# A change to a kernel

A Trainium2 kernel in raw Bass. Each change is traced through the code before it is run; then its result is given, and at the end why.

## The inputs

From the reference program:

~~~python
kernel_name = 'mk_conv_preact_d2_conv_nchw384_r2_e15f68'
~~~

The reference program's inputs, by name, type and shape:

~~~text
x: float32 [16, 192, 32, 32]
L0_conv_in_proj_w: float32 [844, 192]
L0_conv_conv_w: float32 [448, 1, 3, 3]
L0_conv_conv_b: float32 [448]
L0_conv_dt_bias: float32 [12]
L0_conv_A_log: float32 [12]
L0_conv_D: float32 [12]
L0_conv_norm_w: float32 [384]
L0_conv_norm_b: float32 [384]
L0_conv_out_proj_w: float32 [192, 384]
L1_conv_W_proj: float32 [416, 192]
L1_conv_b_proj: float32 [416]
L1_conv_A_log: float32 [192, 16]
L1_conv_D: float32 [192]
L1_conv_dt_bias: float32 [192]
L1_conv_W_out: float32 [192, 192]
L1_conv_b_out: float32 [192]
~~~

## The kernel

This version passes the check below. Parts that the changes do not touch are left out, as marked.

~~~python
from contextlib import ExitStack
import concourse.bass as bass
from concourse import mybir
ALU = mybir.AluOpType
ACT = mybir.ActivationFunctionType
F32 = mybir.dt.float32
BF16 = mybir.dt.bfloat16
AX_X = mybir.AxisListType.X
P = 128
B, C, H, W = 16, 192, 32, 32
L = H * W
Q = 128
NCH = L // Q
CB_ = C - P
GROUP = 6
GEPS = 1e-5
LEPS = 1e-5
DI = 384
NS = 32
NH = 12
HD = 32
XM = DI // P
CONVD = DI + 2 * NS
PROJ0 = 2 * DI + 2 * NS + NH
BC0, DT0 = 2 * DI, 2 * DI + 2 * NS
HPB = 4
NRB = NH // HPB
MASKED = -1e30
S1 = 16
PROJ1 = 2 * C + 2 * S1
BLK = 32
SG = P // BLK
NG = S1 // SG
NB = C // BLK
WB = P // BLK
HALF = L // 2
CPH = HALF // Q
HU = NG * NB
UNITS = 2 * HU
SLOTS = UNITS
FILLS = 8
FILL_AT = (0, 0, 1, 1, 1, 1, 2, 2)
FILL_COPY_AT = (0, 0, 1, 1, 2, 2, 3, 3)
CONV_ORDER = (0, 3, 1, 2)
CONV_AT = (3, 5, 7, 10)
IM_AT = (2, 3, 4, 7)
IM_FILLS = (2, 6, 4, 8)
CONV_BANKS = ((6, 7), (4, 5), (6, 7), (4, 5))
BC_CONV = 1
PW = W + 1
TAPW = 6
IML = (H + 2) * PW + 1
IMB = (H // 2 + 2) * PW + 1
STAGE = IML + 2
BSTAGE = IMB + 2
SSD_AT = 13
SSD_LAST = 9
PRE_AT = SSD_AT + 2 * (NCH - 1) + SSD_LAST
P1_AT = (4, 5, 6, 7)
EARLY_AT = 41
END_AT = (38, 10)
END_STEPS = 4
COL_DB, COL_D, COL_BC = C, 2 * P, 2 * C
WCOLS = 2 * C + 2 * S1
PIECE = (0, 2)
MID = 1
P1_PIECES = ("dA", "BC", "xA", "xdB")
P1_TILES = [(what, h) for what in P1_PIECES for h in range(2)]
BIAS = {"dA": 0, "xdB": 1, "xA": 2, "BC": 3}
K_D2, K_BC, K_XA, K_X2, K_MID = 2, 3, 5, 6, 8
K_ALL = len(P1_TILES)
BC_STORE_AT, MID_STORE_AT, LAST_STORE_AT = 5, 6, 8
OUT_AT = 19
SLOTS_DU, DRING, WRING, HRING, CRING = 4, 3, 2, 3, 6
LEAD = 3
BATCH = 2
BATCHES = UNITS // BATCH
HALF_BATCHES = HU // BATCH
WIDE = NG * WB
WIDE_BATCHES = WIDE // BATCH
def unit(i):
    p = i % HU
    if p < WIDE:
        return p // WB, p % WB
    return (p - WIDE) // (NB - WB), WB + (p - WIDE) % (NB - WB)
def last_of_group(i0, g):
    return i0 + WIDE + (NB - WB) * (g + 1) - 1
def block_load(i):
    return i // HU * NB + unit(i)[1]
FRONT_UNITS = 9
def decay_bank(i):
    if i < FRONT_UNITS:
        return (0, 1, None)[i % 3]
    if i >= 38:
        return i % 2
    return 6 + i % 2 if 31 <= i < 36 else None
DECAY_HOME = [(8 if i < FRONT_UNITS else i % DRING + 8) if decay_bank(i) is None else decay_bank(i) for i in range(UNITS)]
DECAY_BEFORE = [max((j for j in range(i - UNITS, i) if DECAY_HOME[j % UNITS] == DECAY_HOME[i])) for i in range(UNITS)]
LOADS = 2 * NB
FIRST_USE = [min(i for i in range(UNITS) if block_load(i) == j) for j in range(LOADS)]
LAST_USE = [max(i for i in range(UNITS) if block_load(i) == j) for j in range(LOADS)]
class Signal:
    def __init__(self, sem, per_image):
        self.sem, self.per_image = sem, per_image
    def at(self, n, k):
        return n * self.per_image + k
class Steps:
    def __init__(self, eng, raised, n):
        self.eng, self.raised, self.n, self.done = eng, raised, n, 0
    def __call__(self, ins):
        self.done += 1
        ins.then_inc(self.raised.sem, 1)
        self.eng.wait_ge(self.raised.sem, self.raised.at(self.n, self.done))
def build(nc, scratch, x_d, inw_d, cw_d, cb_d, dtb_d, alog0_d, d0_d, nw_d, nb_d, outw_d,
          wp_d, bp_d, alog1_d, d1_d, dtb1_d, wo_d, bo_d, out_d):
    with ExitStack() as ctx:
        def sb(name, shape, dt=F32):
            return ctx.enter_context(nc.sbuf_tensor(name, shape, dt))
        def sem(name):
            return ctx.enter_context(nc.semaphore(name))
        def sig(name, per_image):
            return Signal(sem(name), per_image)
        bank = [ctx.enter_context(nc.psum_tensor(f"bank{i}", [P, 512], F32)) for i in range(8)]
        B_GATE, B_OUT, B_YSUM = 0, 1, 2
        B_XY, B_CBT, B_STATE = 3, 4, 5
        B_LAST = ((6, 7), (0, 1))
        FILL_BANKS = (3, 4, 5)
        B_CSUM, B_DT = 3, 5
        ROW_BANKS = (6, 6, 7)
# ... lines 130 to 152 left out
        dtb = sb("dtb", [P, 1])
        dtt = sb("dtt", [P, HALF])
# ... lines 155 to 199 left out
        at = [0]
        def part(n):
            at[0] += n
            return ssd[:, at[0] - n:at[0]]
# ... lines 204 to 219 left out
        def decay_of(i):
            return dec[:, DECAY_HOME[i] - 8, :] if DECAY_HOME[i] >= 8 else bank[DECAY_HOME[i]][:, :]
# ... lines 222 to 224 left out
        bc_d = nc.dram_tensor("bc_rows", (2, S1, 2, HALF), F32, kind="Internal").ap()
        hst = sb("hst", [P, HRING, HALF])
        carry = sb("carry", [P, HU])
# ... lines 228 to 249 left out
        fill_ps = sig("fill_ps", FILLS)
        fill_copied = sig("fill_copied", FILLS)
        dtt_ready = sig("dtt_ready", 2)
# ... lines 253 to 307 left out
        scanned = sig("scanned", UNITS)
        carried = sig("carried", HU)
# ... lines 310 to 312 left out
        x1_ps = sig("x1_ps", 4)
# ... lines 314 to 322 left out
        def bc(ap, shape):
            return ap.to_broadcast(shape)
        def chunk_at(s, stage):
            c, odd = divmod(s - SSD_AT - stage, 2)
            return c if not odd and 0 <= c < NCH else -1
        def passes(eng, run):
            run(-1, 1, False, False, True, True)
            run(0, 0, True, False, True, True)
            with eng.Fori(0, (B - 4) // 2) as i:
                run(2 * i + 1, 1, True, True, True, True)
                run(2 * i + 2, 0, True, True, True, True)
            run(B - 3, 1, True, True, True, True)
            run(B - 2, 0, True, True, True, False)
            run(B - 1, 1, True, True, False, False)
            run(B, 0, False, True, False, False)
# ... lines 338 to 378 left out
        def _(sp):
            n = [0]
            def load(dst, src):
                sp.dma_start(dst, src, allow_slow_non_contiguous=True).then_inc(s_wload, 16)
                n[0] += 1
            def load_x(k):
                sp.dma_start(xa[:, :], x_d[k, 0:P, :]).then_inc(x_loaded.sem, 16)
                for h in range(2):
                    sp.dma_start(xb[h * CB_:(h + 1) * CB_, :], x_d[k, P:C, h * HALF:(h + 1) * HALF]).then_inc(x_loaded.sem, 16)
# ... lines 388 to 421 left out
            def column(dst, src):
                load(dst, src.rearrange("(p a) -> p a", a=1))
# ... lines 424 to 433 left out
            def keep(par, which, src, piece, done):
                if piece == MID:
                    for h in range(2):
                        sp.dma_start(kept[par, h, P:C, which, :],
                                     src[h * CB_:(h + 1) * CB_, MID, :]).then_inc(done.sem, 16)
                else:
                    h = piece // 2
                    sp.dma_start(kept[par, h, 0:P, which, :], src[:, piece, :]).then_inc(done.sem, 16)
            def keep_rows(h):
                for w in range(2):
                    sp.dma_start(bc_d[h, :, w, :], bcm[w * S1:(w + 1) * S1, h, :]).then_inc(kept_bc.sem, 16)
            def read_block(j, par):
                hf, k = divmod(j, NB)
                src = kept[par, hf, k * BLK:(k + 1) * BLK, :, :].rearrange("d k t -> d (k t)").unsqueeze(1)
                dst = durep[:, j % SLOTS_DU, :, :].rearrange("p k t -> p (k t)")
                sp.dma_start(dst, bc(src, [BLK, SG, 2 * HALF])).then_inc(du_read[j % SLOTS_DU].sem, 16)
            def read_rows(hf, g):
                src = bc_d[hf, SG * g:SG * (g + 1), :, :].rearrange("n w t -> n (w t)").unsqueeze(0)
                dst = bcrep[:, g, :, :].rearrange("p w t -> p (w t)")
                sp.dma_start(dst, bc(src, [BLK, SG, 2 * HALF])).then_inc(bc_read[g].sem, 16)
            def reads(b, s, par, prev):
# ... lines 455 to 460 left out
                if s == 1:
                    if prev:
                        sp.wait_ge(scanned.sem, scanned.at(b - 1, LAST_USE[LOADS - 2] + 1))
                    read_block(2, par)
                    read_rows(0, 1)
                if s == 2:
                    if prev:
                        sp.wait_ge(scanned.sem, scanned.at(b - 1, LAST_USE[LOADS - 1] + 1))
                    read_block(3, par)
                    if prev:
                        sp.wait_ge(hc_ready.sem, hc_ready.at(b - 1, last_of_group(HU, 2) + 1))
                    read_rows(0, 2)
                if s == 3:
                    if prev:
                        sp.wait_ge(hc_ready.sem, hc_ready.at(b - 1, last_of_group(HU, 3) + 1))
                    read_rows(0, 3)
                for j in range(SLOTS_DU, LOADS):
                    free = LAST_USE[j - SLOTS_DU]
                    if s == free + LEAD:
                        sp.wait_ge(scanned.sem, scanned.at(b, free + 1))
                        read_block(j, par)
                for g in range(NG):
# ... lines 483 to 500 left out
            def traffic(b, par, scan, end, first, load_next):
# ... lines 502 to 526 left out
                if first:
                    sp.wait_ge(u1_first.sem, u1_first.at(b + 1, 1))
                    keep(1 - par, 1, u1, 0, kept_first)
                    if scan:
                        sp.wait_ge(hc_ready.sem, hc_ready.at(b, last_of_group(HU, 0) + 1))
                    keep(1 - par, 0, delta, 0, kept_first)
                    sp.wait_ge(p1_copied.sem, p1_copied.at(b + 1, K_BC))
# ... lines 534 to 545 left out
        def _(pool):
            done = [0]
            def made_before(ins):
                done[0] += 1
                ins.then_inc(s_pool, 1)
                pool.wait_ge(s_pool, done[0])
# ... lines 552 to 554 left out
            made_before(nc.gpsimd.memset(dtt[:, :], 0.0))
            nc.gpsimd.memset(boc[:, :], 0.0).then_inc(s_const, 1)
            pool.wait_ge(s_const, 1)
            for t in (ident, identb, maskneg):
# ... lines 559 to 576 left out
            for t, off in ((ga[:, :], 0), (gb[0:CB_, :], P)):
# ... lines 578 to 580 left out
                made_before(nc.gpsimd.affine_select(out=v, in_=v, compare_op=ALU.is_ge, fill=0.0,
                                                    base=GROUP - 1 - off,
                                                    pattern=[[GROUP, 43], [0, GROUP]], channel_multiplier=-1))
            nc.gpsimd.memset(carry[:, :], 0.0).then_inc(s_const, 1)
            pool.wait_ge(s_const, 2)
            pool.wait_ge(s_prep, PREPS)
            def group_rstd(n, g):
                pool.wait_ge(gve_ready.sem, gve_ready.at(n, g + 1))
                nc.gpsimd.tensor_tensor(gr[:, :], gv[:, :], neghalf[:, :], ALU.pow).then_inc(grstd_ready.sem, 1)
            def scaled_x(n, c):
                pool.wait_ge(xt_copied.sem, xt_copied.at(n, c + 1))
                if c == 0:
                    pool.wait_ge(wend_ready.sem, wend_ready.at(n, 1))
                if c >= 2:
                    pool.wait_ge(state_ps.sem, state_ps.at(n, c - 1))
                nc.gpsimd.tensor_tensor(xw[:, c % 2, :].rearrange("p (h d) -> p h d", d=HD),
                                        xtok[:, c % 2, 0:DI].rearrange("p (h d) -> p h d", d=HD),
                                        bc(wend[:, c, :].unsqueeze(2), [P, NH, HD]), ALU.mult).then_inc(xw_ready.sem, 1)
            def layer_rstd(n, c):
                pool.wait_ge(lve_ready.sem, lve_ready.at(n, c + 1))
                k = slice(c % 2, c % 2 + 1)
                nc.gpsimd.tensor_tensor(lrs[:, k], lve[:, k], neghalf[:, 0:1], ALU.pow).then_inc(lrs_ready.sem, 1)
                pool.wait_ge(lrs_ready.sem, lrs_ready.at(n, c + 1))
                nc.gpsimd.tensor_tensor(lmr[:, k], lnm[:, k], lrs[:, k], ALU.mult).then_inc(lmr_ready.sem, 1)
            def first_block(n, s):
                c = chunk_at(s, 5)
                if c >= 0:
                    layer_rstd(n, c)
                c = chunk_at(s, 1)
                if c >= 0:
                    if c < NCH - 1:
                        scaled_x(n, c)
                if s == PRE_AT + 3:
                    group_rstd(n, 1)
            def second_half(n, s, par):
                for piece in (MID, 2):
                    if s == piece + 1:
                        pool.wait_ge(delta_ready.sem, delta_ready.at(n, piece + 1))
                        pool.wait_ge(p1_copied.sem, p1_copied.at(n, (K_MID, K_X2)[piece - 1]))
                        nc.gpsimd.tensor_tensor(u1[:, piece, :], delta[:, piece, :], xcm[:, piece, :], ALU.mult).then_inc(u1_later.sem, 1)
            def states_by_c(n, i, prev):
                hf, (g, k) = i // HU, unit(i)
                pool.wait_ge(scanned.sem, scanned.at(n, i + 1))
                if k == 0:
                    pool.wait_ge(bc_read[g].sem, bc_read[g].at(n, 16 * (hf + 1)))
                if i == last_of_group(0, 0):
                    pool.wait_ge(kept_bc.sem, kept_bc.at(n, 16 * 4))
                if i >= CRING or prev:
                    pool.wait_ge(y_sum_ps.sem, y_sum_ps.at(n, (i - CRING) // BATCH + 1))
                nc.gpsimd.tensor_tensor(hc[:, i % CRING, :], hst[:, i % HRING, :], bcrep[:, g, 1, :],
                                        ALU.mult).then_inc(hc_ready.sem, 1)
            def run(b, par, scan, end, first, more):
                for s in range(SLOTS if scan or first else 2):
                    if s < 2:
                        if end:
                            states_by_c(b - 1, UNITS - 2 + s, False)
                    elif scan:
                        states_by_c(b, s - 2, end)
                    if scan:
                        second_half(b, s, par)
                    if first:
                        first_block(b + 1, s)
                    if more and s == EARLY_AT + 4:
                        group_rstd(b + 2, 0)
            group_rstd(0, 0)
            passes(pool, run)
        @block.scalar
        def _(act):
            nc.scalar.preload_act_table_set(EXP_LN)
            act.wait_ge(s_const, 2)
            for j, (_, n, kn, outs) in enumerate(jobs):
                act.wait_ge(s_wps, j + 1)
                for dst, s, w in outs:
                    src = bank[j % 8][0:kn, s:s + w]
                    nc.scalar.copy(dst, src).then_inc(s_wev, 1)
            act.wait_ge(s_wload, 16 * NLOADS)
            nc.scalar.activation(aneg0[:, :], aneg0[:, :], ACT.Exp).then_inc(s_wev, 1)
            nc.scalar.activation(aneg1[:, :], aneg1[:, :], ACT.Exp).then_inc(s_wev, 1)
            nc.scalar.copy(ga[:, P + CB_:2 * P], ga[:, P:P + CB_]).then_inc(s_wev, 1)
            nc.scalar.copy(gb[0:CB_, P + CB_:2 * P], gb[0:CB_, P:P + CB_]).then_inc(s_wev, 1)
            act.wait_ge(s_wev, copies[-1] + 4)
            nc.scalar.copy(gb[CB_:P, 0:2 * P], gb[0:CB_, 0:2 * P]).then_inc(s_wev, 1)
            act.wait_ge(s_prep, PREPS)
            def staged(t, r0):
                return t[:, r0 * PW + 1:r0 * PW + 1 + 16 * PW].rearrange("p (r w) -> p r w", w=PW)[:, :, 0:W]
            def copy_conv(n, u):
                m = CONV_ORDER[u]
# ... lines 668 to 683 left out
            def copy_fill(n, k):
                ps = bank[FILL_BANKS[k % 3]]
                act.wait_ge(fill_ps.sem, fill_ps.at(n, k + 1))
                m, h = FILL_TILES[k]
                by_row = ps[:, :].rearrange("p (r w) -> p r w", w=W)
                if m == XM:
# ... lines 690 to 692 left out
                    r, other = 17 * PW + 1, bank[FILL_BANKS[(k - 1) % 3]]
                    nc.scalar.copy(bcst[1][0:2 * NS, 1:W + 1], other[0:2 * NS, HALF - W:HALF]).then_inc(fill_copied.sem, 1)
                    ins = nc.scalar.copy(bcst[0][0:2 * NS, r:r + W], ps[0:2 * NS, 0:W])
                else:
# ... lines 697 to 700 left out
            def exp_rows(n, c, r):
                act.wait_ge(row_ps.sem, row_ps.at(n, NRB * c + r + 1))
                if r == 0 and c == 0:
                    act.wait_ge(ncs_ready.sem, ncs_ready.at(n, 1))
                if r == 0 and c >= 2:
                    act.wait_ge(y_ps.sem, y_ps.at(n, c - 1))
                for k in range(HPB):
                    h = HPB * r + k
                    ins = nc.scalar.activation(att[:, c % 2, h, :], bank[ROW_BANKS[r]][:, k * Q:(k + 1) * Q], ACT.Exp,
                                               bias=ncs[:, c, h:h + 1])
                ins.then_inc(row_exp.sem, 1)
            def first_block(n, s, step, par, last, again):
# ... lines 713 to 751 left out
                if c >= 0:
                    exp_rows(n, c, 0)
                    act.wait_ge(xt_ps.sem, xt_ps.at(n, c + 1))
                    if c >= 2:
                        act.wait_ge(xw_ready.sem, xw_ready.at(n, c - 1))
                        act.wait_ge(state_ps.sem, state_ps.at(n, c - 1))
                    nc.scalar.copy(xtok[:, c % 2, :], bank[B_XY][:, :]).then_inc(xt_copied.sem, 1)
                c = chunk_at(s, 5)
                if c >= 0:
# ... lines 761 to 786 left out
            def softplus_parts(n, h, step):
                cc = slice(h, h + 1)
                act.wait_ge(p1_copied.sem, p1_copied.at(n, (1, K_MID, K_D2)[h]))
                act.wait_ge(y_ps.sem, y_ps.at(n, NCH))
                step(nc.scalar.activation(sp_e[:, cc, :], delta[:, cc, :], ACT.Abs))
                nc.scalar.activation(sp_e[:, cc, :], sp_e[:, cc, :], ACT.Exp, scale=-1.0).then_inc(spe_ready.sem, 1)
                act.wait_ge(spe_ready.sem, spe_ready.at(n, h + 1))
                nc.scalar.activation(sp_l[:, cc, :], sp_e[:, cc, :], ACT.Ln, bias=1.0).then_inc(spl_ready.sem, 1)
            def second_half(n, s, par, step):
                if s == 0:
                    softplus_parts(n, MID, step)
                if s == 1:
                    softplus_parts(n, 2, step)
            def decay(n, i, prev, first):
                (g, k), j = unit(i), block_load(i)
                if i == FIRST_USE[j]:
                    read = du_read[j % SLOTS_DU]
                    act.wait_ge(read.sem, read.at(n, 16 * (j // SLOTS_DU + 1)))
                free = DECAY_BEFORE[i]
                if free >= 0 or prev:
                    act.wait_ge(scanned.sem, scanned.at(n, free + 1))
                if first and i == 31:
                    act.wait_ge(row_exp.sem, row_exp.at(n + 1, NRB * NCH))
                if first and i == 38:
                    act.wait_ge(gated.sem, gated.at(n + 1, NCH))
                if first and i == 39:
                    act.wait_ge(x1_ready.sem, x1_ready.at(n + 1, 2 * NCH))
                nc.scalar.activation(decay_of(i), durep[:, j % SLOTS_DU, 0, :], ACT.Exp,
                                     scale=aneg1[:, g * NB + k:g * NB + k + 1]).then_inc(decay_ready.sem, 1)
            def keep_carry(n, i):
                act.wait_ge(scanned.sem, scanned.at(n, i + 1))
                nc.scalar.copy(carry[:, i:i + 1], hst[:, i % HRING, HALF - 1:HALF]).then_inc(carried.sem, 1)
            def copy_wide(n, hf):
                act.wait_ge(y_sum_ps.sem, y_sum_ps.at(n, HALF_BATCHES * hf + WIDE_BATCHES))
                nc.scalar.copy(y1a[:, :], bank[B_YSUM][:, :]).then_inc(y1_copied.sem, 1)
            def copy_rest(n, hf):
                r = slice(hf * CB_, (hf + 1) * CB_)
                act.wait_ge(y_sum_ps.sem, y_sum_ps.at(n, HALF_BATCHES * (hf + 1)))
                nc.scalar.copy(y1b[r, :], bank[B_YSUM][r, :]).then_inc(y1_copied.sem, 1)
            def finish(n, s, h, par):
                j = s - END_AT[h]
                t = slice(h * HALF, (h + 1) * HALF)
                if j == 1:
                    act.wait_ge(o1_ps.sem, o1_ps.at(n, 2 * h + 1))
                    nc.scalar.activation(x1a[par][:, t], bank[B_LAST[h][0]][:, :], ACT.Identity,
                                         bias=boc[:, 0:1]).then_inc(out_ready.sem, 1)
                if j == 3:
                    act.wait_ge(o1_ps.sem, o1_ps.at(n, 2 * h + 2))
                    r = slice(h * CB_, (h + 1) * CB_)
                    nc.scalar.activation(x1b[par][r, :], bank[B_LAST[h][1]][r, :], ACT.Identity,
                                         bias=boc[r, 1:2]).then_inc(out_ready.sem, 1)
            def run(b, par, scan, end, first, more):
                step = Steps(act, act_steps, b + 1)
                mid_step = Steps(act, act_mid_steps, b)
                for s in range(SLOTS if scan or first else END_AT[1] + END_STEPS):
                    if scan:
                        for i in (0, 1) if s == 0 else (s + 1,) if s + 1 < UNITS else ():
                            decay(b, i, end, first)
                        if 2 <= s < HU + 2:
                            keep_carry(b, s - 2)
                    if scan:
                        second_half(b, s, par, mid_step)
                    if first:
                        first_block(b + 1, s, step, 1 - par, scan, end)
                    if scan:
                        for hf in range(2):
                            if s == hf * HU + BATCH * WIDE_BATCHES + 2:
                                copy_wide(b, hf)
                        if s == HU + 2:
                            copy_rest(b, 0)
                    if end:
                        if s == 2:
                            copy_rest(b - 1, 1)
                        finish(b - 1, s, 1, 1 - par)
                    if scan:
                        finish(b, s, 0, par)
                assert not first or step.done == ACT_STEPS, step.done
            passes(act, run)
        @block.vector
        def _(dve):
            dve.wait_ge(s_const, 2)
            nc.vector.tensor_reduce(sel[:, :], ident[:, :].rearrange("p (c n) -> p c n", n=SG), AX_X, ALU.add).then_inc(s_prep, 1)
            nc.vector.tensor_reduce(eye, ident[:, :].rearrange("p (g c) -> p c g", c=BLK), AX_X, ALU.add).then_inc(s_prep, 1)
            dve.wait_ge(s_wload, 16 * NLOADS)
            dve.wait_ge(s_prep, 2)
# ... lines 872 to 880 left out
            dve.wait_ge(s_wev, copies[-1] + 5)
            nc.vector.tensor_scalar(gb[:, 0:2 * P], gb[:, 0:2 * P], 0.5, None, ALU.mult).then_inc(s_prep, 1)
            nc.vector.tensor_tensor(p1b[:, 0:2], p1b[:, 0:2], p1b[:, 4:6], ALU.add).then_inc(s_prep, 1)
            nc.vector.tensor_scalar(diag1a[:, :], ident[:, :], d1c[:, 0:1], None, ALU.mult).then_inc(s_prep, 1)
            nc.vector.tensor_scalar(diag1b[:, :], ident[:, :], d1c[:, 1:2], None, ALU.mult).then_inc(s_prep, 1)
            nc.vector.tensor_scalar(aneg0[:, :], aneg0[:, :], -1.0, None, ALU.mult).then_inc(s_prep, 1)
            nc.vector.tensor_scalar(aneg1[:, :], aneg1[:, :], -1.0, None, ALU.mult).then_inc(s_prep, 1)
            dve.wait_ge(s_prep, PREPS)
            def channel_stats(t, k, h):
                return nc.vector.bn_stats(st[:, k, h, :], t[:, h * HALF:(h + 1) * HALF])
            def channel_moments():
                nc.vector.memset(spare[:, :], 0.0)
                nc.vector.bn_aggr(mv[:, 0, :], st[:, 0, :, :].rearrange("p a s -> p (a s)")).then_inc(stats_ready.sem, 1)
                nc.vector.bn_aggr(mv[:, 1, :], st[:, 1, 0, :]).then_inc(stats_ready.sem, 1)
            def group_deviation(n, g, step):
                dve.wait_ge(gmean_ps.sem, gmean_ps.at(n, g + 1))
                step(nc.vector.tensor_scalar(gm[:, :], bank[4 - g][:, 0:2], 1.0 / GROUP, None, ALU.mult))
                step(nc.vector.tensor_tensor(gd[:, :], mv[:, :, 0], gm[:, :], ALU.subtract))
                step(nc.vector.tensor_tensor(gd[:, :], gd[:, :], gd[:, :], ALU.mult))
                nc.vector.tensor_tensor(gq[:, :], gd[:, :], mv[:, :, 1], ALU.add).then_inc(gdev_ready.sem, 1)
            def group_variance(n, g):
                dve.wait_ge(gvar_ps.sem, gvar_ps.at(n, g + 1))
                nc.vector.tensor_scalar(gv[:, :], bank[4][:, 2:4], 1.0 / GROUP, GEPS, ALU.mult, ALU.add).then_inc(gve_ready.sem, 1)
            def normalise_groups(n, g, ta, tb):
                dve.wait_ge(grstd_ready.sem, grstd_ready.at(n, g + 1))
                nc.vector.tensor_scalar(xna[:, :], ta, gm[:, 0:1], gr[:, 0:1], ALU.subtract, ALU.mult).then_inc(xn_ready.sem, 1)
                nc.vector.tensor_scalar(xnb[:, :], tb, gm[:, 1:2], gr[:, 1:2], ALU.subtract, ALU.mult).then_inc(xn_ready.sem, 1)
            def softplus(v, e, l, u, out, step):
                step(nc.vector.tensor_scalar(u, e, 1.0, None, ALU.add))
                step(nc.vector.scalar_tensor_tensor(u, u, -1.0, e, ALU.add, ALU.subtract))
                step(nc.vector.tensor_tensor(u, l, u, ALU.subtract))
                return nc.vector.scalar_tensor_tensor(out, v, 0.0, u, ALU.max, ALU.add)
            def carry_state(n, c, step):
                sv = state[0:NS, :].rearrange("p (h d) -> p h d", d=HD)
                dve.wait_ge(state_ps.sem, state_ps.at(n, c + 1))
                if c == 0:
                    nc.vector.tensor_copy(state[0:NS, :], bank[B_STATE][0:NS, 0:DI]).then_inc(state_ready.sem, 1)
                    return
                step(nc.vector.tensor_tensor(sv, sv, bc(cexp[0:NS, 1, c, :].unsqueeze(2), [NS, NH, HD]), ALU.mult))
                nc.vector.tensor_tensor(state[0:NS, :], state[0:NS, :], bank[B_STATE][0:NS, 0:DI], ALU.add).then_inc(state_ready.sem, 1)
            def from_state(n, c):
                dve.wait_ge(inter_ps.sem, inter_ps.at(n, c))
                nc.vector.tensor_tensor(yint[:, c % 2, :].rearrange("p (h d) -> p h d", d=HD),
                                        bank[B_STATE][:, 0:DI].rearrange("p (h d) -> p h d", d=HD),
                                        bc(cexp[:, 0, c, :].unsqueeze(2), [P, NH, HD]), ALU.mult).then_inc(yint_ready.sem, 1)
            def plus_dx(n, c):
                dve.wait_ge(y_ps.sem, y_ps.at(n, c + 1))
                for m in range(XM):
                    ins = nc.vector.scalar_tensor_tensor(ydx[:, m, :], xs[m][:, c * Q:(c + 1) * Q], dcol[:, m:m + 1],
                                                         bank[B_XY][:, m * Q:(m + 1) * Q], ALU.mult, ALU.add)
                ins.then_inc(ydx_ready.sem, 1)
            def chunk_output(n, c, step):
# ... lines 933 to 937 left out
                else:
                    dve.wait_ge(yint_ready.sem, yint_ready.at(n, c))
                    ins = nc.vector.tensor_tensor(y0[:, c % 2, :], yint[:, c % 2, :], bank[B_XY][:, 0:DI], ALU.add)
                ins.then_inc(y0_ready.sem, 1)
                dve.wait_ge(y0_ready.sem, y0_ready.at(n, c + 1))
                step(nc.vector.bn_stats(lst[:, c % 2, :], y0[:, c % 2, :]))
                nc.vector.memset(spare[:, :], 0.0)
                step(nc.vector.bn_aggr(lmv[:, c % 2, :], lst[:, c % 2, :]))
                nc.vector.tensor_scalar(lnm[:, c % 2:c % 2 + 1], lmv[:, c % 2, 0:1], -1.0, None, ALU.mult)
                nc.vector.tensor_scalar(lve[:, c % 2:c % 2 + 1], lmv[:, c % 2, 1:2], LEPS, None, ALU.add).then_inc(lve_ready.sem, 1)
            def attention(n, c):
                dve.wait_ge(row_exp.sem, row_exp.at(n, NRB * (c + 1)))
                dve.wait_ge(cb_ps.sem, cb_ps.at(n, c + 1))
                a = att[:, c % 2, :, :]
                nc.vector.tensor_tensor(a, a, bc(bank[B_CBT][:, 0:Q].unsqueeze(1), [P, NH, Q]), ALU.mult).then_inc(att_ready.sem, 1)
            def gate(n, c):
                dve.wait_ge(yt_made.sem, yt_made.at(n, c + 1))
                dve.wait_ge(z_ps.sem, z_ps.at(n, c + 1))
                yz = yzt[:, c % 2, :, :].rearrange("p m q -> p (m q)")
                nc.vector.tensor_tensor(yz, yz, bank[B_GATE][:, 0:DI], ALU.mult).then_inc(gated.sem, 1)
            def residual(n, c, par):
                dve.wait_ge(o0_ps.sem, o0_ps.at(n, c + 1))
                t = slice(c * Q, (c + 1) * Q)
                nc.vector.tensor_tensor(x1a[par][:, t], bank[B_OUT][:, 0:Q], xa[:, t], ALU.add).then_inc(x1_ready.sem, 1)
                r, t = slice(c // CPH * CB_, (c // CPH + 1) * CB_), slice(c % CPH * Q, (c % CPH + 1) * Q)
                nc.vector.tensor_tensor(x1b[par][r, t], bank[B_OUT][r, Q:2 * Q], xb[r, t], ALU.add).then_inc(x1_ready.sem, 1)
            def first_block_soon(n, s, step, par, last, again):
                if s == 0:
                    if last:
                        dve.wait_ge(p1_ps.sem, p1_ps.at(n - 1, K_ALL))
                    normalise_groups(n, 0, xa[:, :], xb[:, :])
                if s == 2:
                    dve.wait_ge(fill_ps.sem, fill_ps.at(n, 6))
                    for h in range(2):
                        nc.vector.tensor_scalar(dtt[(1 - h) * CB_:(1 - h) * CB_ + NH, :], bank[FILL_BANKS[(4 + h) % 3]][2 * NS:2 * NS + NH, :],
                                                dtb[2 * NS:2 * NS + NH, :], None, ALU.add).then_inc(dtt_ready.sem, 1)
                if s == 5:
                    dve.wait_ge(dtl_ready.sem, dtl_ready.at(n, 1))
                    step(softplus(dtx[:, :, :], dte[:, :, :], dtl[:, :, :], dtu[:, :, :], dt0[:, :, :], step))
                    nc.vector.tensor_tensor(da0[:, :, :], dt0[:, :, :], bc(aneg0[:, :].unsqueeze(1), [P, NCH, NH]),
                                            ALU.mult).then_inc(da_ready.sem, 1)
                if s == 6:
                    step(nc.vector.tensor_scalar(lndt[:, :, :], dt0[:, :, :], TINY, None, ALU.max))
                    dve.wait_ge(cs_ps.sem, cs_ps.at(n, 1))
                    step(nc.vector.tensor_copy(csum[:, :, :, :].rearrange("p a c h -> p (a c h)"),
                                               bank[B_CSUM][:, 0:2 * NCH * NH]))
                    nc.vector.tensor_tensor(wend[:, :, :], csum[:, 1, :, :], csum[:, 0, :, :], ALU.subtract).then_inc(csum_ready.sem, 1)
                if s == 8:
                    dve.wait_ge(lndt_ready.sem, lndt_ready.at(n, 1))
                    nc.vector.tensor_tensor(ncs[:, :, :], lndt[:, :, :], csum[:, 0, :, :], ALU.subtract).then_inc(ncs_ready.sem, 1)
                    dve.wait_ge(wexp_ready.sem, wexp_ready.at(n, 1))
                    nc.vector.tensor_tensor(wend[:, :, :], wend[:, :, :], dt0[:, :, :], ALU.mult).then_inc(wend_ready.sem, 1)
                c = chunk_at(s, 3)
                if 0 <= c < NCH - 1:
# ... lines 992 to 996 left out
                if c >= 0:
                    plus_dx(n, c)
                c = chunk_at(s, 2)
                if c >= 1:
                    from_state(n, c)
                if s == PRE_AT + 2:
                    group_deviation(n, 1, step)
                if s == PRE_AT + 3:
                    group_variance(n, 1)
                if s == PRE_AT + 4:
                    normalise_groups(n, 1, x1a[par][:, :], x1b[par][:, :])
            def loaded_stats(n, step):
                dve.wait_ge(x_loaded.sem, x_loaded.at(n, 48))
                for h in range(2):
                    channel_stats(xa, 0, h)
                step(channel_stats(xb, 1, 0))
                channel_moments()
            def first_block_later(n, s, step, par, again):
                c = chunk_at(s, 2)
                if c >= 0:
                    attention(n, c)
                c = chunk_at(s, 4)
                if c >= 0:
                    chunk_output(n, c, step)
                c = chunk_at(s, SSD_LAST)
                if c >= 0:
                    if c == 0 and again:
                        dve.wait_ge(stored.sem, stored.at(n - 2, 48))
                    residual(n, c, par)
                if c in (CPH - 1, NCH - 1):
                    h = c // CPH
                    dve.wait_ge(x1_ready.sem, x1_ready.at(n, 2 * (c + 1)))
                    channel_stats(x1a[par], 0, h)
                    if h:
                        step(channel_stats(x1b[par], 1, 0))
                        channel_moments()
                if s == PRE_AT + 6:
                    softplus_piece(n, 0, step)
                if s == PRE_AT + 7:
                    dve.wait_ge(delta_ready.sem, delta_ready.at(n, 1))
                    dve.wait_ge(p1_copied.sem, p1_copied.at(n, K_XA))
                    nc.vector.tensor_tensor(u1[:, 0, :], delta[:, 0, :], xcm[:, 0, :], ALU.mult).then_inc(u1_first.sem, 1)
            def softplus_piece(n, h, step):
                cc = slice(h, h + 1)
                dve.wait_ge(spl_ready.sem, spl_ready.at(n, h + 1))
                d = delta[:, cc, :]
                softplus(d, sp_e[:, cc, :], sp_l[:, cc, :], u1[:, cc, :], d, step).then_inc(delta_ready.sem, 1)
            def inputs(n, i, prev):
                hf, (g, k), j = i // HU, unit(i), block_load(i)
                if i == FIRST_USE[j]:
                    read = du_read[j % SLOTS_DU]
# ... lines 1048 to 1053 left out
                if i >= WRING or prev:
                    dve.wait_ge(scanned.sem, scanned.at(n, i - WRING + 1))
                nc.vector.tensor_tensor(wr[:, i % WRING, :], durep[:, j % SLOTS_DU, 1, :], bcrep[:, g, 0, :],
                                        ALU.mult).then_inc(w_made.sem, 1)
            def scan_unit(n, i, prev):
                hf, g = i // HU, i % HU
                dve.wait_ge(decay_ready.sem, decay_ready.at(n, i + 1))
                dve.wait_ge(w_made.sem, w_made.at(n, i + 1))
                if i >= HRING or prev:
                    dve.wait_ge(hc_ready.sem, hc_ready.at(n, i - HRING + 1))
                    if HRING <= i < HU + HRING:
                        dve.wait_ge(carried.sem, carried.at(n, i - HRING + 1))
                if hf:
                    dve.wait_ge(carried.sem, carried.at(n, g + 1))
                nc.vector.tensor_tensor_scan(hst[:, i % HRING, :], decay_of(i), wr[:, i % WRING, :],
                                             carry[:, g:g + 1] if hf else 0.0, ALU.mult, ALU.add).then_inc(scanned.sem, 1)
            early = Steps(dve, dve_early_steps, 0)
            loaded_stats(0, early)
            group_deviation(0, 0, early)
            group_variance(0, 0)
            def run(b, par, scan, end, first, more):
                step = Steps(dve, dve_steps, b + 1)
                early = Steps(dve, dve_early_steps, b + 2)
                mid_step = Steps(dve, dve_mid_steps, b)
                for s in range(SLOTS if scan or first else END_AT[1] + END_STEPS):
                    if first:
                        first_block_soon(b + 1, s, step, 1 - par, scan, end)
                    if s == 0:
                        if end:
                            scan_unit(b - 1, UNITS - 1, False)
                    elif scan:
                        scan_unit(b, s - 1, end)
                    if scan:
                        inputs(b, s, end)
                        for piece in (MID, 2):
                            if s == piece:
                                softplus_piece(b, piece, mid_step)
                    if first:
                        first_block_later(b + 1, s, step, 1 - par, end)
                    if more and s == EARLY_AT:
                        loaded_stats(b + 2, early)
                    if more and s == EARLY_AT + 2:
                        group_deviation(b + 2, 0, early)
                    if more and s == EARLY_AT + 3:
                        group_variance(b + 2, 0)
                assert not first or step.done == DVE_STEPS, step.done
            passes(dve, run)
        @block.tensor
        def _(pe):
# ... lines 1103 to 1110 left out
            def mm(out, lhsT, rhs, start, stop):
                return nc.tensor.matmul(out, lhsT, rhs, start=start, stop=stop, skip_group_check=True)
            def group_sum(out, stats):
                for m in range(2):
                    mm(out[:, m:m + 1], ga[:, m * P:(m + 1) * P], stats[0], True, False)
                    ins = mm(out[:, m:m + 1], gb[:, m * P:(m + 1) * P], stats[1], False, True)
                return ins
            def group_means(n, g):
                pe.wait_ge(stats_ready.sem, stats_ready.at(n, 2 * g + 2))
                group_sum(bank[4 - g][:, 0:2], (mv[:, 0, 0:1], mv[:, 1, 0:1])).then_inc(gmean_ps.sem, 1)
            def group_variances(n, g):
                pe.wait_ge(gdev_ready.sem, gdev_ready.at(n, g + 1))
                group_sum(bank[4][:, 2:4], (gq[:, 0:1], gq[:, 1:2])).then_inc(gvar_ps.sem, 1)
            def fill(n, k):
# ... lines 1125 to 1129 left out
                for h in range(2):
                    if k + h >= 3:
                        pe.wait_ge(fill_copied.sem, fill_copied.at(n, k + h - 2))
                    if k + h == 7:
                        pe.wait_ge(dtt_ready.sem, dtt_ready.at(n, 1))
                    mm(ps[h][0:w, :], wt0a[:, c0:c0 + w], xna[:, h * HALF:(h + 1) * HALF], True, False)
                for h in range(2):
                    rows = slice(h * CB_, (h + 1) * CB_)
                    mm(ps[h][0:w, :], wt0b[rows, m * P:m * P + w], xnb[rows, :], False, True).then_inc(fill_ps.sem, 1)
            def step_lengths(n):
                pe.wait_ge(dtt_ready.sem, dtt_ready.at(n, 2))
                pe.wait_ge(fill_copied.sem, fill_copied.at(n, 6))
                for c in range(CPH):
                    ins = nc.tensor.transpose(bank[B_DT][:, c * P:(c + 1) * P], dtt[:, c * Q:(c + 1) * Q], ident[:, :])
                ins.then_inc(dt_ps.sem, 1)
            def windows(v, p0, n):
                return v[:, p0:p0 + n * PW].rearrange("p (r w) -> p r w", w=PW)[:, :, 0:W]
# ... lines 1147 to 1172 left out
            def rows(n, c, r):
                ps = bank[ROW_BANKS[r]]
                for k in range(HPB):
                    h = HPB * r + k
                    nc.tensor.matmul(ps[:, k * Q:(k + 1) * Q], bc(csum[:, 0, c, h:h + 1], [P, P]), ident[:, :],
                                     start=(k == 0), stop=False, is_transpose=True, skip_group_check=True)
                mm(ps[:, :].rearrange("p (h q) -> p h q", q=Q), identb[:, :],
                   bc(maskneg[:, :].unsqueeze(1), [P, HPB, Q]), False, True).then_inc(row_ps.sem, 1)
            def transposed_x(n, c):
                t = slice(c * Q, (c + 1) * Q)
                if c == CPH:
                    pe.wait_ge(conv_done.sem, conv_done.at(n, 2 * len(CONV_ORDER)))
                if c >= 2:
                    pe.wait_ge(y0_ready.sem, y0_ready.at(n, c - 1))
                for m in range(XM):
                    nc.tensor.transpose(bank[B_XY][:, m * P:(m + 1) * P], xs[m][:, t], ident[:, :])
                nc.tensor.transpose(bank[B_XY][:, DI:DI + P], bs[:, t], ident[:, :]).then_inc(xt_ps.sem, 1)
            def b_by_c(n, c):
                t = slice(c * Q, (c + 1) * Q)
                if c >= 1:
                    pe.wait_ge(att_ready.sem, att_ready.at(n, c))
                if c >= 2:
                    pe.wait_ge(yt_made.sem, yt_made.at(n, c - 1))
                mm(bank[B_CBT][:, 0:Q], bs[:, t], cs_[:, t], True, True).then_inc(cb_ps.sem, 1)
            def own_state(n, c):
                pe.wait_ge(xw_ready.sem, xw_ready.at(n, c + 1))
                if c >= 1:
                    pe.wait_ge(yint_ready.sem, yint_ready.at(n, c))
                mm(bank[B_STATE][:, 0:DI], xtok[:, c % 2, DI:DI + P], xw[:, c % 2, :], True, True).then_inc(state_ps.sem, 1)
            def from_state(n, c):
                pe.wait_ge(state_ready.sem, state_ready.at(n, c))
                mm(bank[B_STATE][:, 0:DI], cs_[:, c * Q:(c + 1) * Q], state[:, :], True, True).then_inc(inter_ps.sem, 1)
            def chunk_output(n, c):
                t = slice(c * Q, (c + 1) * Q)
                if c < NCH - 1:
                    pe.wait_ge(xt_copied.sem, xt_copied.at(n, c + 2))
                else:
                    pe.wait_ge(y0_ready.sem, y0_ready.at(n, c))
                pe.wait_ge(att_ready.sem, att_ready.at(n, c + 1))
                for h in range(NH):
                    r0, q0 = h % HPB * HD, h // HPB * Q
                    ins = mm(bank[B_XY][r0:r0 + HD, q0:q0 + Q], xtok[:, c % 2, h * HD:(h + 1) * HD], att[:, c % 2, h, :],
                             True, True)
                ins.then_inc(y_ps.sem, 1)
            def output_by_token(n, c):
                pe.wait_ge(ydx_ready.sem, ydx_ready.at(n, c + 1))
                for m in range(XM):
                    ins = nc.tensor.transpose(bank[B_XY][:, m * Q:(m + 1) * Q], ydx[:, m, :], ident[:, :])
                ins.then_inc(yb_ps.sem, 1)
            def transposed_y(n, c):
                pe.wait_ge(ynorm_ready.sem, ynorm_ready.at(n, c + 1))
                if c + 1 < NCH:
                    pe.wait_ge(att_ready.sem, att_ready.at(n, c + 2))
                if c >= 1:
                    pe.wait_ge(yt_made.sem, yt_made.at(n, c))
                for m in range(XM):
                    ins = nc.tensor.transpose(bank[B_CBT][:, (m + 1) * Q:(m + 2) * Q],
                                              y0[:, c % 2, m * P:(m + 1) * P], ident[:, :])
                ins.then_inc(yt_ps.sem, 1)
            def gate(n, c):
                t = slice(c * Q, (c + 1) * Q)
                if c >= 1:
                    pe.wait_ge(gated.sem, gated.at(n, c))
                for m in range(XM):
                    o = bank[B_GATE][:, m * Q:(m + 1) * Q]
                    mm(o, wt0a[:, m * P:(m + 1) * P], xna[:, t], True, False)
                    ins = mm(o, wtz[:, c // CPH, m * P:(m + 1) * P], xnb[:, c % CPH * Q:(c % CPH + 1) * Q], False, True)
                ins.then_inc(z_ps.sem, 1)
            def projected(n, c):
                pe.wait_ge(gated.sem, gated.at(n, c + 1))
                if c >= 1:
                    pe.wait_ge(x1_ready.sem, x1_ready.at(n, 2 * c))
                r = c // CPH * CB_
                for m, (r, w) in enumerate(((0, P), (r, CB_))):
                    for j in range(XM):
                        ins = mm(bank[B_OUT][r:r + w, m * Q:(m + 1) * Q], wo0[:, j, m * P:m * P + w], yzt[:, c % 2, j, :],
                                 j == 0, j == XM - 1)
                ins.then_inc(o0_ps.sem, 1)
# ... lines 1251 to 1311 left out
            def project(n, j):
                what = P1_PIECES[j]
                c0, w = {"xA": (0, P), "xdB": (P, P), "dA": (COL_D, P), "BC": (COL_BC, 2 * S1)}[what]
                outs = [bank[P1_BANKS[2 * j + h]][(h * w if what == "BC" else 0):(h * w if what == "BC" else 0) + w, :]
                        for h in range(2)]
                for h in range(2):
                    mm(outs[h], wt1a[:, c0:c0 + w], xna[:, h * HALF:(h + 1) * HALF], True, False)
                for h in range(2):
                    rows = slice(h * CB_, (h + 1) * CB_)
                    mm(outs[h], wt1b[rows, c0:c0 + w], xnb[rows, :], False, True).then_inc(p1_ps.sem, 1)
            def start_rest(n, hf):
                r = slice(hf * CB_, (hf + 1) * CB_)
                pe.wait_ge(y1_copied.sem, y1_copied.at(n, 2 * hf + 1))
                pe.wait_ge(p1_copied.sem, p1_copied.at(n, K_MID))
                mm(bank[B_YSUM][r, :], diag1b[:, r], xcm[:, MID, :], True, False)
# ... lines 1327 to 1357 left out
            def run(b, par, scan, end, first, more):
                for s in range(SLOTS if scan or first else END_AT[1] + END_STEPS):
                    if s in (0, BATCH):
                        if end:
                            sum_states(b - 1, BATCHES - 2 + s // BATCH, False)
                    elif scan and s > 2 and (s - 2) % BATCH == 0:
                        sum_states(b, (s - 2) // BATCH - 1, end)
                    for hf in range(2):
                        if scan and s == hf * HU + WIDE + 3:
                            start_rest(b, hf)
                    if end:
                        if scan and s == END_AT[1]:
                            pe.wait_ge(scanned.sem, scanned.at(b, 8))
                        if not scan and s == END_AT[1]:
                            pe.wait_ge(scanned.sem, scanned.at(b - 1, UNITS))
                        finish(b - 1, s, 1, 1 - par)
                        if s == SSD_AT + 5:
                            pe.wait_ge(out_ready.sem, out_ready.at(b - 1, 4))
                    if scan:
                        if first and s == END_AT[0]:
                            pe.wait_ge(row_exp.sem, row_exp.at(b + 1, NRB * NCH))
                        if s == END_AT[0]:
                            pe.wait_ge(scanned.sem, scanned.at(b, 36))
                    if first:
                        first_block(b + 1, s, end if scan else None)
                    if scan:
                        finish(b, s, 0, par)
                    if more and s == EARLY_AT + 1:
                        pe.wait_ge(p1_copied.sem, p1_copied.at(b + 1, 4))
                        group_means(b + 2, 0)
                    if more and s == EARLY_AT + 2:
                        group_variances(b + 2, 0)
# ... lines 1390 to 1392 left out
EXP_LN = "natural_log_exp_and_others"
NLOADS = 79
PREPS = 14
DVE_STEPS = 35
DVE_EARLY_STEPS = 4
ACT_STEPS = 2
DVE_MID_STEPS = 6
ACT_MID_STEPS = 2
FILL_TILES = {k: (m, k % 2) for k, m in enumerate((0, 0, 1, 1, XM, XM, 2, 2))}
TINY = 1.1754944e-38
_INS = [("x", (B, C, L)), ("L0_conv_in_proj_w", (PROJ0, C)), ("L0_conv_conv_w", (CONVD, 9)),
# ... lines 1404 to 1408 left out
def kernel(**inputs):
# ... lines 1410 to 1415 left out
    for name, shape in _INS:
        a = _np.ascontiguousarray(inputs[name]).reshape(shape)
        arrays[f"in_{name}_dram"] = a
        args.append(nc.dram_tensor(f"in_{name}_dram", shape, _mybir.dt.from_np(a.dtype), kind="ExternalInput").ap())
    args.append(nc.dram_tensor("out_0_dram", (B, C, L), _mybir.dt.float32, kind="ExternalOutput").ap())
    scratch = nc.dram_tensor("scratch", (2, 2, C, L), _mybir.dt.float32, kind="Internal").ap()
# ... lines 1422 to 1425 left out
~~~

## The check

Each version is built for the chip and then run in the instruction-level simulator with its race detector on. The run must end, and the outputs must be finite and agree with the reference within bounds. A version can fail by a data race, a semaphore race, a deadlock, NaN or inf, wrong values, a read of memory that it has not written, or a refusal by the build. The simulator fills memory that was never written with NaN and refuses most reads of bytes that still belong to an earlier tile.

## Change 1, to the kernel above

~~~diff
--- before.py
+++ after.py
@@ -87,15 +87,17 @@
     return i0 + WIDE + (NB - WB) * (g + 1) - 1
 def block_load(i):
     return i // HU * NB + unit(i)[1]
-FRONT_UNITS = 9
+FRONT_UNITS = 12
 def decay_bank(i):
     if i < FRONT_UNITS:
-        return (0, 1, None)[i % 3]
+        return (0, 1, None, None)[i % 4]
     if i >= 38:
         return i % 2
     return 6 + i % 2 if 31 <= i < 36 else None
-DECAY_HOME = [(8 if i < FRONT_UNITS else i % DRING + 8) if decay_bank(i) is None else decay_bank(i) for i in range(UNITS)]
+DECAY_HOME = [(i % 2 + 8 if i < FRONT_UNITS else i % DRING + 8) if decay_bank(i) is None else decay_bank(i) for i in range(UNITS)]
 DECAY_BEFORE = [max((j for j in range(i - UNITS, i) if DECAY_HOME[j % UNITS] == DECAY_HOME[i])) for i in range(UNITS)]
+def decays_made(s):
+    return min(max(min(s + 3, FRONT_UNITS), s + 2), UNITS)
 LOADS = 2 * NB
 FIRST_USE = [min(i for i in range(UNITS) if block_load(i) == j) for j in range(LOADS)]
 LAST_USE = [max(i for i in range(UNITS) if block_load(i) == j) for j in range(LOADS)]
@@ -629,6 +631,8 @@
                     pool.wait_ge(y_sum_ps.sem, y_sum_ps.at(n, (i - CRING) // BATCH + 1))
                 nc.gpsimd.tensor_tensor(hc[:, i % CRING, :], hst[:, i % HRING, :], bcrep[:, g, 1, :],
                                         ALU.mult).then_inc(hc_ready.sem, 1)
+                if hf == 0:
+                    nc.gpsimd.tensor_copy(carry[:, i:i + 1], hst[:, i % HRING, HALF - 1:HALF]).then_inc(carried.sem, 1)
             def run(b, par, scan, end, first, more):
                 for s in range(SLOTS if scan or first else 2):
                     if s < 2:
@@ -813,9 +817,6 @@
                     act.wait_ge(x1_ready.sem, x1_ready.at(n + 1, 2 * NCH))
                 nc.scalar.activation(decay_of(i), durep[:, j % SLOTS_DU, 0, :], ACT.Exp,
                                      scale=aneg1[:, g * NB + k:g * NB + k + 1]).then_inc(decay_ready.sem, 1)
-            def keep_carry(n, i):
-                act.wait_ge(scanned.sem, scanned.at(n, i + 1))
-                nc.scalar.copy(carry[:, i:i + 1], hst[:, i % HRING, HALF - 1:HALF]).then_inc(carried.sem, 1)
             def copy_wide(n, hf):
                 act.wait_ge(y_sum_ps.sem, y_sum_ps.at(n, HALF_BATCHES * hf + WIDE_BATCHES))
                 nc.scalar.copy(y1a[:, :], bank[B_YSUM][:, :]).then_inc(y1_copied.sem, 1)
@@ -840,10 +841,8 @@
                 mid_step = Steps(act, act_mid_steps, b)
                 for s in range(SLOTS if scan or first else END_AT[1] + END_STEPS):
                     if scan:
-                        for i in (0, 1) if s == 0 else (s + 1,) if s + 1 < UNITS else ():
+                        for i in range(decays_made(s - 1) if s else 0, decays_made(s)):
                             decay(b, i, end, first)
-                        if 2 <= s < HU + 2:
-                            keep_carry(b, s - 2)
                     if scan:
                         second_half(b, s, par, mid_step)
                     if first:
@@ -966,11 +965,6 @@
                     if last:
                         dve.wait_ge(p1_ps.sem, p1_ps.at(n - 1, K_ALL))
                     normalise_groups(n, 0, xa[:, :], xb[:, :])
-                if s == 2:
-                    dve.wait_ge(fill_ps.sem, fill_ps.at(n, 6))
-                    for h in range(2):
-                        nc.vector.tensor_scalar(dtt[(1 - h) * CB_:(1 - h) * CB_ + NH, :], bank[FILL_BANKS[(4 + h) % 3]][2 * NS:2 * NS + NH, :],
-                                                dtb[2 * NS:2 * NS + NH, :], None, ALU.add).then_inc(dtt_ready.sem, 1)
                 if s == 5:
                     dve.wait_ge(dtl_ready.sem, dtl_ready.at(n, 1))
                     step(softplus(dtx[:, :, :], dte[:, :, :], dtl[:, :, :], dtu[:, :, :], dt0[:, :, :], step))
@@ -1012,6 +1006,11 @@
                 step(channel_stats(xb, 1, 0))
                 channel_moments()
             def first_block_later(n, s, step, par, again):
+                if s == 2:
+                    dve.wait_ge(fill_ps.sem, fill_ps.at(n, 6))
+                    for h in range(2):
+                        nc.vector.tensor_scalar(dtt[(1 - h) * CB_:(1 - h) * CB_ + NH, :], bank[FILL_BANKS[(4 + h) % 3]][2 * NS:2 * NS + NH, :],
+                                                dtb[2 * NS:2 * NS + NH, :], None, ALU.add).then_inc(dtt_ready.sem, 1)
                 c = chunk_at(s, 2)
                 if c >= 0:
                     attention(n, c)
~~~

### Trace

1. Hunks, in order.
- `FRONT_UNITS` 9 → 12, and `decay_bank`, `DECAY_HOME`: where the decays of units 0..11 live, in PSUM banks 0/1 and `dec` slots 8/9. `DECAY_BEFORE` follows. `decays_made(s)` is new.
- Pool `states_by_c`: new `tensor_copy` hst → `carry`, raising `carried`.
- Act: `keep_carry` and its `scanned` wait removed.
- Act `run`: decays issued by `decays_made`, and the `keep_carry` call goes.
- DVE: the two `dtt` writes (banks 4/5 → `dtt`, `dtt_ready`) leave `first_block_soon` and enter the top of `first_block_later`, still at s == 2.

2. Constants. `NB` = 6, `NG` = 4, `WB` = 4, so `HU` = 24, `UNITS` = 48, `WIDE` = 16. `decays_made(0)` = max(min(3,12),2) = 3, so units 0,1,2 go at s=0. s=1 gives 4 (unit 3), s=6 gives 9 (unit 8), s=7 unit 9, s=9 gives 12 (unit 11), and s=10 gives max(12,12) = 12, none. s=11 gives 13 (unit 12). s=46 gives 48 and s=47 gives 48. Each of the 48 decays is issued once and in order, so `decay_ready.at(n, i + 1)` keeps its meaning.

3. Homes. i%4 = 0 → bank 0 (0,4,8); 1 → bank 1 (1,5,9); 2 → slot 8 (2,6,10); 3 → slot 9 (3,7,11). Then 12 → 8, 13 → 9, 14 → 10. Does a decay overwrite one still unread? Unit 8 has `DECAY_BEFORE` 4 and waits `scanned` 5. Unit 11 has 7 and waits 8. Unit 12 has 10 and waits 11. Unit 14's predecessor is unit 29 of the previous image, -19, taken through `if free >= 0 or prev`. For decay against decay, `act.wait_ge(scanned.sem, scanned.at(n, free + 1))` closes it. `dec` indices stay at 0..2, within the ring of 3.

4. The earlier decays also need their du block earlier. Unit 2 at act s=0 waits for `du_read[2]`, raised by sp's s=1 `read_block(2, par)` after `scanned.at(b - 1, 47)`. Unit 3 at act s=1 waits for block 3, whose wait is `scanned.at(b - 1, 48)`. Unit 47 of image b-1 is scanned at DVE s=0, with its decay issued in the preceding act pass. Nothing in the printed sp code before these reads depends on act's s=0 or s=1 work of this pass. Parts of `reads` and `traffic` are left out, and no cycle appears in the printed lines.

5. Carry on Pool. The copy reads `hst[:, i % HRING, HALF - 1:HALF]` after `pool.wait_ge(scanned.sem, scanned.at(n, i + 1))`. Could the ring slot be overwritten first? Scan i waits for `carried.at(n, i - HRING + 1)` for `HRING <= i < HU + HRING`, and the copy itself raises it. Could `carry[:, i]` be overwritten while the previous image's unit 24+i reads it? The scans of image n-1 all finish before `scanned` reaches n*48+i+1. The initial memset is waited for through `s_const` 2. Both operands are SBUF, legal for GpSimd, and all partitions stay on their own core. The count is 24 per image, matching `sig("carried", HU)`. The copy stands behind hc(i), and scan i+3 already needed hc(i), so no new cycle arises.

6. The `dtt` writes now follow `scan_unit(b, 1)`, `inputs(b, 2)` and `softplus_piece(b, 2)` on DVE. Do any of those need `dtt_ready`? The scan needs decay 1 and w 1. The piece needs `spl_ready` 3 from act s=1, which precedes act's `first_block` in that step. PE's fill for k+h == 7 waits for `dtt_ready` 1, but scan 1 needs no such fill. Banks 4/5 are still held until the write by PE's `dtt_ready` waits at fill 7 and in `step_lengths`. With the hidden parts not guessed at, this hunk shows no fault.

7. Who else uses banks 0 and 1 during the front units? `B_LAST = ((6, 7), (0, 1))`: the second-half output of the previous image lands there, and act's `finish` reads `bank[B_LAST[h][0]]` at j == 1 and `[1]` at j == 3, with `END_AT[1]` = 10. So act reads bank 0 at s=11 after `o1_ps` 3, and bank 1 at s=13 after `o1_ps` 4. PE guards its entry with
`if scan and s == END_AT[1]: pe.wait_ge(scanned.sem, scanned.at(b, 8))`
followed by `finish(b - 1, s, 1, 1 - par)`.

8. Does 8 still cover the last front decay in those banks? Before the change, bank units were 0,1,3,4,6,7; the last was 7, so `scanned` 8 was exact. Now they are 0,1,4,5,8,9. Unit 8 sits in bank 0 and its reader, `tensor_tensor_scan(..., decay_of(8), ...)`, raises `scanned` to 9. Unit 9 in bank 1 raises it to 10. The wait no longer covers either.

9. Is there another order for bank 0? In PE's s=10, `sum_states(b, 3, end)` comes first. It concerns units 6 and 7, whose `hc_ready` 8 implies `scanned` 8 only. Batch 4 (units 8, 9) is summed at s=12, after the first output. The last input of the b-1 output comes from `copy_rest(b - 1, 1)` at act s=2, long before. Act's own later waits do not help: decay 11 needs `scanned` 8, and `keep_carry`, which used to hold act at s=10 until `scanned` 9, is gone. In pass b = B-1, `first` is False, so not even `first_block` stands between.

10. Middle trip with numbers, b=1. Scan 7 finishes, `scanned` = 48+8. DVE proceeds to unit 8 and streams 512 columns of bank 0. Pool makes hc 7, PE sums batch 3, passes its wait at 8, and the output matmul writes bank 0. Nothing orders that write with scan 8's read, and the matmul may even destroy the decays before they are read. PE's `finish` body is left out, but act needs `o1_ps` 3 for bank 0 at its s=11, and PE can raise it only from its s=10 or s=11 call. Neither follows a wait for `scanned` 9 in the printed lines, since at s=11 no `sum_states` is called.

11. Bank 1 is mended by chance if its output is issued at j=2: at s=12 `sum_states(b, 4)` comes first and reaches `hc_ready` 10, hence `scanned` 10. Bank 0 has no such cover. The PSUM page of the Trainium skill says a TensorE write and a VectorE read in one bank and quadrant at once is a collision that the hardware does not arbitrate.

12. Weighing. Carry, homes and `dtt` close on the waits quoted. The stale constant 8 in PE's guard leaves the bank 0 write unordered against scan 8, on every pass having both `scan` and `end`. A race detector would report this before wrong values are compared. A deadlock from hidden lines is the lesser possibility. The forecast is a data race on PSUM bank 0.

Verdict before the run: it fails with a data race (chance of passing: 5 in 100).

### Result

The version failed with a data race.

~~~text
PsumBankConflict: PSUM bank conflict (core 0): PE WRITE(bank0) and the earlier DVE READ(bank0) both use PSUM bank 0, partitions 0-31, and nothing orders them: the earlier instruction is DVE instruction #503 and engine PE is only synchronized with DVE instructions through #501.
Prior Instruction I-7370 : DVE TensorScalarPtr wait:S[carried]>=R[DVE_tmp_7367] out=[dt.float32@hst_set+1024:[[1536, 128], [1, 512]]] in=[dt.float32@bank0_set:[[512, 128], [1, 512]], 0, dt.float32@wr_set:[[1024, 128], [1, 512]]] op0=AluOpType.mult reverse0=False op1=AluOpType.add reverse1=False apply_transpose=False is_tensor_scalar_addr=False is_scalar_tensor_tensor=True is_tensor_tensor_scan=True negate_second_output=False  update:S[scanned]++1
Current Instruction I-13040 :  PE Matmult wait:S[scanned]>=R[PE_tmp_13034] out=[dt.float32@bank0_set:[[512, 128], [1, 512]]] in=[dt.float32@x1a0_set+512:[[1024, 128], [1, 512]], dt.float32@ident_set:[[128, 128], [1, 128]]] start_tensor_calc=True stop_tensor_calc=False tile_size=(128, 128) tile_position=(0, 0)  update:S[x1_ps]++1
~~~

## Trying a fix

Steps 8 to 10 found this fault. DVE #503 reads bank0 into the hst slot at +1024 (8 % HRING = 2) with wr slot 0, so it is unit 8. PE's matmul, in the same message, is ordered only through #501. The guard needs count 10, covering units 8 and 9.

~~~diff
--- before.py
+++ after.py
@@ -1367,5 +1367,5 @@
                     if end:
                         if scan and s == END_AT[1]:
-                            pe.wait_ge(scanned.sem, scanned.at(b, 8))
+                            pe.wait_ge(scanned.sem, scanned.at(b, 10))
                         if not scan and s == END_AT[1]:
                             pe.wait_ge(scanned.sem, scanned.at(b - 1, UNITS))
~~~

Count 10 is raised by the scan of unit 9, the last front reader of banks 0 and 1, so both output banks are free. Scan 9 needs decay 9 from act s=7, hc_ready 7 and carried 7, none visibly from PE's s=10. The guard at 36 still covers units 31 to 35. The remaining risk is a cycle through left-out lines or a later race from the moved carry or dtt writes. Chance of passing: 86 in 100.

The patched version passed the check.

The run confirms that a guard at `scanned` 10 removes the reported conflict and causes no deadlock there; the patched version was not run on a chip. It cures the fault by making PE wait for scans 8 and 9 before the output of image b-1. Bank 1 alone was not tested. Units 38 and 44 also have bank 0 and both slots, but they start from `carry`; the initial value 0 in the message singles out unit 8.

## Why change 1 failed

The deciding rule, one bank and quadrant for one engine at a time, stands in the message and the PSUM page of the Trainium skill. Before the change the last front units in banks 0 and 1 were 6 and 7, so PE's count of 8 was exact. That page measures a hardware error and wrong data for colliding reads, so a run on the chip can end with an error and wrong values. This version was not run there.

The trace in hindsight. Step 8 decided it, and step 9 closed the other route through batch 3; both hold. The message confirms the bank 0 half. Steps 9 to 11 leaned on the left-out bodies of `finish` and `sum_states`. Step 10's claim that PE can raise `o1_ps` 3 only from its s=10 or s=11 call is not borne out by the printed lines: act would simply wait, and the decays that batch 4 needs are already issued. The race does not rest on that claim, since the matmul in the message waits on `scanned` and is ordered only through #501. Step 11's cover for bank 1 depends on when that output is issued and stays untested. The pass of the patched version, which keeps the Pool carry copy, the earlier decays, their homes and the moved `dtt` writes, supports steps 2 to 6 as far as the simulator goes.

To carry over. When a change alters which units have operands in a shared PSUM bank, recompute the last such unit for each bank and compare it with every count, such as `scanned.at(b, 8)`, that guards the bank's next writer.
